# A change to a kernel

A Trainium2 kernel in Tile for eight cores. Each change is traced through the code before it is run; then its result is given, and at the end why.

## The inputs

From the reference program:

~~~python
kernel_name = 'mk_audio_tower_d1_tok_audfeat1024_r4_69e794'
~~~

The reference program's inputs, by name, type and shape, before any split over the cores:

~~~text
x: bfloat16 [32, 750, 256]
L0_tok_h0: bfloat16 [8]
L0_attn_Wk: bfloat16 [256, 256]
L0_attn_Wr: bfloat16 [256, 256]
L0_attn_Wo: bfloat16 [256, 256]
L0_attn_time_decay: bfloat16 [256]
L0_attn_time_first: bfloat16 [256]
L0_ffn_router_w: bfloat16 [256, 8]
L0_ffn_router_b: bfloat16 [8]
L0_ffn_W1: bfloat16 [8, 256, 1024]
L0_ffn_b1: bfloat16 [8, 1024]
L0_ffn_W2: bfloat16 [8, 1024, 256]
L0_ffn_b2: bfloat16 [8, 256]
~~~

## The kernel

This version passes the check below.

~~~python
import contextlib
from concourse import mybir
import concourse.bass as bass
from concourse.replica_groups import get_cc_xor_peer_info
F32 = mybir.dt.float32
BF = mybir.dt.bfloat16
I32 = mybir.dt.int32
U32 = mybir.dt.uint32
AF = mybir.ActivationFunctionType
OP = mybir.AluOpType
AX = mybir.AxisListType
NEG = -1e38
EPS = 1e-5
NOV = 5
ND = 5
KB = 2
NA = 4
NST = 2
P = 128
ZROW = P * (8 + NOV)
TW = 37
WW = 128 + TW + 128
def input_shard_spec():
    return {"x": (("core_a", "core_b", "hbm"), None, None)}
def kernel(tc, ins, outs):
    nc = tc.nc
    x, out = ins["x"], outs[0]
    V, S, G, T = nc.vector, nc.scalar, nc.gpsimd, nc.tensor
    stt = V.scalar_tensor_tensor
    with contextlib.ExitStack() as es:
        cst = es.enter_context(tc.sbuf_pool(name="cst", bufs=1))
        wk = es.enter_context(tc.sbuf_pool(name="wk", bufs=2))
        ps = es.enter_context(tc.psum_pool(name="ps", bufs=1))
        dr = es.enter_context(tc.tile_pool(name="dr", bufs=1, space=bass.MemoryType.DRAM))
        def psum(tag, shape, dt=F32, bufs=2):
            return ps.tile(shape, dt, tag=tag, name=tag, bufs=bufs)
        def sb(name, shape, dt=F32):
            return cst.tile(shape, dt, name=name)
        def tmp(name, shape, dt=F32, bufs=2):
            return wk.tile(shape, dt, tag=name, name=name, bufs=bufs)
        S.add_instruction(mybir.InstLoadActFuncSet(name=nc.get_next_instruction_name(), act_func_set_id=6))
        h0b = sb("h0b", [P, 8], BF)
        nc.sync.dma_start(out=h0b[:], in_=ins["L0_tok_h0"][None, :].to_broadcast([P, 8]))
        xs = sb("xs", [P, 4, 6, 256], BF)
        def load_x(eng, b):
            eng.dma_start(out=xs[:, b, 0:5, :], in_=x[b, 0:640, :].rearrange("(k p) c -> p k c", p=P))
            eng.dma_start(out=xs[0:110, b, 5, :], in_=x[b, 640:750, :])
        load_x(nc.scalar, 0)
        load_x(nc.sync, 1)
        wnat = sb("wnat", [P, 3, 2, 256], BF)
        for i, n in enumerate(["L0_attn_Wk", "L0_attn_Wr", "L0_attn_Wo"]):
            (nc.scalar if i == 0 else nc.sync).dma_start(out=wnat[:, i], in_=ins[n][:, :].rearrange("(k p) c -> p k c", p=P))
        tdn = sb("tdn", [4, P], BF)
        for i, n in enumerate(["L0_attn_time_decay", "L0_attn_time_first"]):
            nc.scalar.dma_start(out=tdn[2 * i:2 * i + 2, :], in_=ins[n].rearrange("(k p) -> k p", p=P))
        load_x(nc.sync, 2)
        load_x(nc.sync, 3)
        rw = sb("rw", [P, 2, 8], BF)
        nc.sync.dma_start(out=rw[:], in_=ins["L0_ffn_router_w"][:, :].rearrange("(k p) e -> p k e", p=P))
        rb = sb("rb", [P, 8], BF)
        nc.sync.dma_start(out=rb[:], in_=ins["L0_ffn_router_b"][None, :].to_broadcast([P, 8]))
        b1n = sb("b1n", [64, P], BF)
        nc.sync.dma_start(out=b1n[:], in_=ins["L0_ffn_b1"][:, :].rearrange("e (k p) -> (e k) p", p=P))
        b2 = sb("b2", [8, 256], BF)
        nc.sync.dma_start(out=b2[:], in_=ins["L0_ffn_b2"][:, :])
        w1 = sb("w1", [P, 8, 2, 1024], BF)
        w2 = sb("w2", [P, 8, 8, 256], BF)
        for e in range(8):
            nc.sync.dma_start(out=w1[:, e], in_=ins["L0_ffn_W1"][e].rearrange("(k p) f -> p k f", p=P))
            nc.sync.dma_start(out=w2[:, e], in_=ins["L0_ffn_W2"][e].rearrange("(k p) d -> p k d", p=P))
        every1 = sb("every", [P, 8, 3, 256], BF)
        V.memset(every1[:, 0:4], 0.0)
        zero = sb("zero", [P, 512], BF)
        V.memset(zero[:], 0.0)
        acc_ps = [[psum("h", [P, 2, 256], bufs=4) for _ in range(2)] for _ in range(2)]
        for _ in range(3):
            for t in acc_ps[0] + acc_ps[1]:
                T.matmul(t[:], lhsT=zero[:, 0:P], rhs=zero[:], start=True, stop=True, skip_group_check=True)
        eq = sb("eq", [P, TW, 22], BF)
        G.memset(eq[:], 1.0)
        G.affine_select(out=eq[:], in_=eq[:], compare_op=OP.is_equal, fill=0.0, base=18,
                        pattern=[[-4, TW], [-1, 22]], channel_multiplier=1)
        ident = sb("ident", [P, P], BF)
        G.memset(ident[:], 1.0)
        G.affine_select(out=ident[:], in_=ident[:], compare_op=OP.is_equal, fill=0.0, base=0,
                        pattern=[[-1, P]], channel_multiplier=1)
        hpad = sb("hpad", [P, 36])
        V.memset(hpad[:], 0.0)
        wide = sb("wide", [P, 3, WW], BF)
        G.memset(wide[:, :, 0:128], 0.0)
        G.memset(wide[:, :, 128 + 29:WW], 0.0)
        V.tensor_copy(hpad[:, 14:22], h0b[:])
        prod = sb("prod", [P, 22, 8])
        hrev = sb("hrev", [P, 8])
        V.tensor_copy(hrev[:], h0b[:, ::-1])
        hsh = bass.AP(tensor=hpad[:].tensor, offset=hpad[:].offset, ap=[list(hpad[:].ap[0]), [1, 22], [2, 8]])
        V.tensor_tensor(out=prod[:], in0=hsh, in1=hrev[:, None, :].to_broadcast([P, 22, 8]), op=OP.mult)
        gt_ = sb("gt_", [P, 7, 22], BF)
        with nc.allow_low_precision("conv taps go to bf16"):
            def taps(k, a, b):
                V.tensor_reduce(out=gt_[:, k], in_=prod[:, :, a:b], axis=AX.X, op=OP.add)
            taps(0, 0, 8)
            tp = sb("tp", [P, TW, 22], BF)
            V.tensor_tensor(out=tp[:], in0=eq[:], in1=gt_[:, 0:1, :].to_broadcast([P, TW, 22]), op=OP.mult)
            V.tensor_reduce(out=wide[:, 1, 128:128 + TW], in_=tp[:], axis=AX.X, op=OP.add)
            V.tensor_copy(wide[:, 0, 131:128 + TW], wide[:, 1, 131:128 + TW])
            V.tensor_copy(wide[:, 2, 128:128 + 29], wide[:, 1, 128:128 + 29])
            for k, col, w_, rng in ((0, 0, 0, ((0, 2), (0, 4), (0, 6))), (1, 29, 2, ((2, 8), (4, 8), (6, 8)))):
                for m, (a, b) in enumerate(rng):
                    taps(1 + 3 * k + m, a, b)
                tq = sb(f"tq{k}", [P, 3, 22], BF)
                V.tensor_tensor(out=tq[:], in0=eq[:, col:col + 3, :], in1=gt_[:, 1 + 3 * k:4 + 3 * k], op=OP.mult)
                V.tensor_reduce(out=wide[:, w_, 128 + col:131 + col], in_=tq[:], axis=AX.X, op=OP.add)
        wT = sb("wT", [P, 4, 2, 256], BF)
        for i in range(3):
            pt = psum("H", [P, 2, 2, P], BF)
            for a in range(2):
                for b in range(2):
                    T.transpose(pt[:, b, a], wnat[:, i, a, b * P:(b + 1) * P], ident[:])
            S.copy(wT[:, i].rearrange("p b (a q) -> p b a q", a=2), pt[:])
            if i == 0:
                V.tensor_scalar(out=wT[:, 3].rearrange("p b (a q) -> p b a q", a=2), in0=pt[:], scalar1=-1.0, scalar2=None, op0=OP.mult)
        pt = psum("mm", [P, 4], BF, 1)
        T.transpose(pt[:], tdn[:], ident[0:4, 0:4])
        tdu = sb("tdu", [P, 4])
        S.copy(tdu[:], pt[:])
        w = sb("w", [P, 2])
        uw = sb("uw", [P, 2])
        S.activation(w[:], tdu[:, 0:2], AF.Exp)
        V.tensor_scalar(out=w[:], in0=w[:], scalar1=-1.0, scalar2=None, op0=OP.mult)
        V.tensor_add(uw[:], w[:], tdu[:, 2:4])
        w3 = sb("w3", [P, 3, 2], BF)
        wrest = sb("wrest", [P, 2])
        V.tensor_copy(w3[:, 0], w[:])
        V.tensor_sub(wrest[:], w[:], w3[:, 0])
        V.tensor_copy(w3[:, 1], wrest[:])
        V.tensor_sub(wrest[:], wrest[:], w3[:, 1])
        V.tensor_copy(w3[:, 2], wrest[:])
        wrow = sb("wrow", [3, 2, P], BF)
        pt = psum("mm", [3, 2, P], BF, 1)
        for ht in range(2):
            T.transpose(pt[:, ht], w3[:, :, ht], ident[:])
        S.copy(wrow[:], pt[:])
        ones3 = sb("ones3", [3, 2, 191], BF)
        G.memset(ones3[:], 1.0)
        nuw = sb("nuw", [P, 2])
        V.tensor_scalar(out=nuw[:], in0=uw[:], scalar1=-1.0, scalar2=None, op0=OP.mult)
        zf = sb("zf", [P, 1])
        V.memset(zf[:], 0.0)
        epst = sb("epst", [P, 1])
        V.memset(epst[:], EPS)
        axs, bxs = [], []
        for hf in range(2):
            for lst, nm, v, dt in ((axs, "ax", 0.0, BF), (bxs, "bx", 0.0, BF)):
                t = sb(f"{nm}{hf}", [P, 2, 2, 194], dt)
                G.memset(t[:, :, :, 0:1], v)
                lst.append(t)
        iota1 = sb("iota1", [P, P], BF)
        G.iota(iota1[:], pattern=[[1, P]], base=1, channel_multiplier=0, allow_small_or_imprecise_dtypes=True)
        iota8 = sb("iota8", [P, 8])
        G.iota(iota8[:], pattern=[[1, 8]], base=0, channel_multiplier=0, allow_small_or_imprecise_dtypes=True)
        rowb = sb("rowb", [P, 8])
        G.iota(rowb[:], pattern=[[128, 8]], base=-1, channel_multiplier=0, allow_small_or_imprecise_dtypes=True)
        early = sb("early", [P, 8])
        G.memset(early[:], 0.0)
        G.memset(early[:, 0:ND], 1.0)
        ones = sb("ones", [P, P], BF)
        G.memset(ones[:], 1.0)
        tri = sb("tri", [P, P], BF)
        G.affine_select(out=tri[:], in_=ones[:], compare_op=OP.is_gt, fill=0.0, base=0,
                        pattern=[[1, P]], channel_multiplier=-1)
        jcol = sb("jcol", [P, NOV, 8])
        G.iota(jcol[:], pattern=[[1, NOV], [0, 8]], base=0, channel_multiplier=0, allow_small_or_imprecise_dtypes=True)
        b1f = sb("b1f", [P, 8, 8])
        nb1 = sb("nb1", [P, 8, 8])
        b1m = sb("b1m", [P, 8, 4, 8], BF)
        b2c = sb("b2c", [8, 256], BF)
        G.memset(b1m[:], 0.0)
        pt = psum("mm", [P, 64], BF, 1)
        T.transpose(pt[:], b1n[:], ident[0:64, 0:64])
        S.copy(b1f[:].rearrange("p e k -> p (e k)"), pt[:])
        G.tensor_scalar(out=nb1[:], in0=b1f[:], scalar1=-1.0, scalar2=None, op0=OP.mult)
        for e in range(8):
            G.tensor_copy(b1m[:, e, :, e], b1f[:, e, 0:4])
        def bias_setup():
            pc = psum("H", [8, 256])
            for e in range(8):
                for f in range(4):
                    T.matmul(pc[:], lhsT=b1m[:, e, f, :], rhs=w2[:, e, f, :], start=e == 0 and f == 0, stop=e == 7 and f == 3)
            V.tensor_add(b2c[:], pc[:], b2[:])
        WIN = [
            [(0, kb, 0) for kb in (1, 2, 3, 0)],
            [(0, 3, 128), (0, 4, 128), (1, 1, -64), (1, 0, -64), (0, 5, 128)],
            [(1, kb, 64) for kb in range(1, 6)],
        ]
        def mma(dst, lhsT, rhs):
            T.matmul(dst, lhsT=lhsT, rhs=rhs, start=False, stop=True, skip_group_check=True)
        def conv(hf, dst, i):
            for b, kb, t0 in WIN[i]:
                K = 110 if kb == 5 else P
                off = 128 + t0 - 32 * kb
                mma(dst, wide[0:K, 0 if kb == 0 else (2 if kb == 5 else 1), off:off + 128], xs[0:K, 2 * hf + b, kb, :])
        last = {}
        def layernorm(hp):
            st = tmp("st", [P, 3, 6])
            mv = tmp("mv", [P, 3, 2])
            for i in range(3):
                V.bn_stats(out=st[:, i], in_=hp[i])
                V.bn_aggr(out=mv[:, i], in_=st[:, i])
            rs = tmp("rs", [P, 3])
            S.activation(rs[:], mv[:, :, 1], AF.Ln, bias=epst[:])
            S.activation(rs[:], rs[:], AF.Exp, scale=-0.5)
            nm = tmp("nm", [P, 3])
            stt(out=nm[:], in0=mv[:, :, 0], scalar=-1.0, in1=rs[:], op0=OP.mult, op1=OP.mult)
            xn = [tmp(f"xn{i}", [P, 256], BF) for i in range(3)]
            for i in range(3):
                if i == 2:
                    V.tensor_scalar(out=xn[i][:], in0=hp[i], scalar1=rs[:, i:i + 1], scalar2=nm[:, i:i + 1], op0=OP.mult, op1=OP.add)
                else:
                    last["act"] = S.activation(xn[i][:], hp[i], AF.Identity, bias=nm[:, i:i + 1], scale=rs[:, i:i + 1])
            return xn
        def transp(xn, tag, bank="mm"):
            xT = tmp(tag, [P, 2, 384], BF)
            for c in range(2):
                pt = psum(bank, [P, 3, P], BF, 1)
                for i in range(3):
                    T.transpose(pt[:, i], xn[i][:, c * P:(c + 1) * P], ident[:])
                if c:
                    S.copy(xT[:, c], pt[:])
                else:
                    V.tensor_copy(xT[:, c], pt[:])
            return xT
        yd = [dr.tile([ZROW + 1, 256], BF, name=f"yd{hf}") for hf in range(2)]
        xd = [nc.dram_tensor(f"xd{hf}", [ZROW, 256], BF) for hf in range(2)]
        for t, lo, n in ((xd[0], NA, 8 + NOV - NA), (xd[1], NA, 8 + NOV - NA)):
            nc.sync.dma_start(out=t[lo * P:(lo + n) * P, :].rearrange("(n p) c -> p n c", p=P), in_=zero[:, None, 0:256].to_broadcast([P, n, 256]))
        G.dma_start(out=yd[1][ZROW:ZROW + 1, :], in_=zero[0:1, 0:256])
        mine = [[sb(f"mine{hf}{i}", [P, 256], BF) for i in range(3)] for hf in range(2)]
        every = [xs[:].rearrange("p b (a i) c -> p (b a) i c", a=2), every1[:]]
        state = [None, None]
        def front(hf):
            acc = acc_ps[hf]
            hp = [acc[0][:, 0], acc[0][:, 1], acc[1][:, 0]]
            for i in range(3):
                conv(hf, hp[i], i)
            xn = layernorm(hp)
            xT = transp(xn, f"xT{hf}", "m" if hf else "mm")
            def t4(nm, dt=BF):
                return tmp(f"{nm}{hf}", [P, 2, 2, 192], dt, 1)
            v, er, e2, s1, s2, ev, n1, dn = (t4(n) for n in ("v", "er", "e2", "s1", "s2", "ev", "n1", "dn"))
            nd, m1 = (t4(n, F32) for n in ("nd", "m1"))
            m2, sa, sc = (tmp(n, [P, 2, 2, 192], F32, 1) for n in ("m2", "sa", "sc"))
            er1 = er
            xb = xT[:].rearrange("p c (b t) -> p c b t", b=2)
            def proj(j, ht, tag, bufs):
                pt = psum(tag, [P, 2, 192], bufs=bufs)
                for c in range(2):
                    T.matmul(pt[:], lhsT=wT[:, j, c, ht * P:(ht + 1) * P], rhs=xT[:, c, :], start=c == 0, stop=c == 1)
                return pt
            G.memset(nd[:, :, :, 0:1], NEG)
            for ht in range(2):
                pt = psum("H" if hf == 0 else "m", [P, 2, 191], bufs=2 if hf == 0 else 1)
                col = slice(ht * P, (ht + 1) * P)
                for c in range(2):
                    T.matmul(pt[:], lhsT=wT[:, 0, c, col], rhs=xb[:, c, :, 0:191], start=c == 0, stop=False)
                    T.matmul(pt[:], lhsT=wT[:, 3, c, col], rhs=xb[:, c, :, 1:192], start=False, stop=False)
                T.matmul(pt[:], lhsT=wrow[:, ht], rhs=ones3[:], start=False, stop=True)
                for b in range(2):
                    V.tensor_tensor_scan(out=nd[:, ht, b, 1:192], data0=zf[:].to_broadcast([P, 191]), data1=pt[:, b],
                                         initial=0.0, op0=OP.max, op1=OP.add)
            for ht in range(2):
                pt = proj(1, ht, "m" if hf or ht == 0 else "mm", 1)
                S.copy(v[:, ht], pt[:])
                S.activation(er[:, ht], pt[:], AF.Exp, scale=-1.0)
                G.tensor_scalar(out=er1[:, ht], in0=er[:, ht], scalar1=1.0, scalar2=None, op0=OP.add)
            state[hf] = dict(hp=hp, acc=acc)
            def wkv():
                wkv_body(hf, v, er, e2, s1, s2, ev, n1, dn, nd, m1, m2, sa, sc)
            state[hf]["wkv"] = wkv
        def wkv_body(hf, v, er, e2, s1, s2, ev, n1, dn, nd, m1, m2, sa, sc):
            ax, bx = axs[hf], bxs[hf]
            e1, n2, o, er1 = m1, er, s2, er
            D = er
            for ht in range(2):
                if hf == 0:
                    V.tensor_scalar(out=m1[:, ht], in0=nd[:, ht], scalar1=0.0, scalar2=-1.0, op0=OP.min, op1=OP.mult)
                else:
                    S.activation(m1[:, ht], nd[:, ht], AF.Relu, scale=-1.0)
                (G if hf or ht else V).tensor_scalar(out=m2[:, ht], in0=nd[:, ht], scalar1=0.0, scalar2=None, op0=OP.max)
                S.activation(e1[:, ht], m1[:, ht], AF.Exp, scale=-1.0)
                S.activation(e2[:, ht], m2[:, ht], AF.Exp, scale=-1.0)
                S.activation(sc[:, ht], nd[:, ht], AF.Relu, bias=nuw[:, ht:ht + 1])
                S.activation(sa[:, ht], nd[:, ht], AF.Relu, bias=uw[:, ht:ht + 1], scale=-1.0)
                S.activation(s2[:, ht], sc[:, ht], AF.Exp, scale=-1.0)
                S.activation(s1[:, ht], sa[:, ht], AF.Exp, scale=-1.0)
            for ht in range(2):
                (G if hf or ht else V).tensor_tensor(out=ev[:, ht], in0=e2[:, ht], in1=v[:, ht], op=OP.mult)
                G.tensor_tensor(out=n1[:, ht], in0=s2[:, ht], in1=v[:, ht], op=OP.mult)
                for b in range(2):
                    V.tensor_tensor_scan(out=bx[:, ht, b, 1:193], data0=e1[:, ht, b], data1=e2[:, ht, b],
                                         initial=0.0, op0=OP.mult, op1=OP.add)
                V.tensor_tensor(out=dn[:, ht], in0=s1[:, ht], in1=bx[:, ht, :, 0:192], op=OP.mult)
                V.tensor_tensor(out=dn[:, ht], in0=dn[:, ht], in1=s2[:, ht], op=OP.add)
                V.tensor_tensor(out=D[:, ht], in0=er1[:, ht], in1=dn[:, ht], op=OP.mult)
                S.activation(sa[:, ht], D[:, ht], AF.Ln)
                S.activation(dn[:, ht], sa[:, ht], AF.Exp, scale=-1.0)
                for b in range(2):
                    V.tensor_tensor_scan(out=ax[:, ht, b, 1:193], data0=e1[:, ht, b], data1=ev[:, ht, b],
                                         initial=0.0, op0=OP.mult, op1=OP.add)
                V.tensor_tensor(out=n2[:, ht], in0=s1[:, ht], in1=ax[:, ht, :, 0:192], op=OP.mult)
                V.tensor_tensor(out=n1[:, ht], in0=n1[:, ht], in1=n2[:, ht], op=OP.add)
                V.tensor_tensor(out=o[:, ht], in0=n1[:, ht], in1=dn[:, ht], op=OP.mult)
            state[hf]["of"] = o[:].rearrange("p a b t -> p a (b t)")
        def route(hf):
            hp, acc, of = (state[hf][k] for k in ("hp", "acc", "of"))
            spare = acc[1][:, 1]
            for i in range(3):
                for ht in range(2):
                    mma(hp[i], of[:, ht, i * P:(i + 1) * P], wT[:, 2, ht, :])
            xn2 = layernorm(hp)
            x2T = transp(xn2, f"xT{hf}")
            lg = tmp("lg", [P, 3, 8])
            mx = tmp("mx", [P, 3, 8])
            ix = tmp("ix", [P, 3, 8], U32)
            ptl = spare[:, 0:24].rearrange("p (i e) -> p i e", e=8)
            for i in range(3):
                for c in range(2):
                    mma(ptl[:, i], x2T[:, c, i * P:(i + 1) * P], rw[:, c, :])
            V.tensor_add(lg[:], ptl, rb[:, None, :].to_broadcast([P, 3, 8]))
            for i in range(3):
                V.max(out=mx[:, i], in_=lg[:, i])
                V.max_index(out=ix[:, i], in_max=mx[:, i], in_values=lg[:, i])
            gt = tmp("gt", [P, 2, 3])
            V.tensor_sub(gt[:, 1], mx[:, :, 1], mx[:, :, 0])
            S.activation(gt[:, 1], gt[:, 1], AF.Exp)
            ixf = tmp("ixf", [P, 3, 2])
            V.tensor_copy(ixf[:], ix[:, :, 0:2])
            M12 = tmp("M12", [P, 2, 3, 8])
            for k in range(2):
                V.tensor_tensor(out=M12[:, k], in0=iota8[:, None, :].to_broadcast([P, 3, 8]),
                                in1=ixf[:, :, k:k + 1].to_broadcast([P, 3, 8]), op=OP.is_equal)
            M = tmp("M", [P, 3, 8], BF)
            V.tensor_add(M[:], M12[:, 0], M12[:, 1])
            ppos = spare[:, 32:64].rearrange("p (i e) -> p i e", e=8)
            for i in range(3):
                for j in range(i + 1):
                    mma(ppos[:, i], tri[:] if j == i else ones[:], M[:, j])
            for j in range(3):
                mma(ppos[:, 3], ones[:], M[:, j])
            pos1 = tmp("pos1", [P, 4, 8])
            last[f"pos{hf}"] = stt(out=pos1[:, 0:3], in0=ppos[:, 0:3], scalar=1.0, in1=M[:], op0=OP.add, op1=OP.mult)
            V.tensor_copy(pos1[:, 3], ppos[:, 3])
            V.tensor_scalar(out=gt[:, 0], in0=gt[:, 1], scalar1=1.0, scalar2=None, op0=OP.add)
            V.reciprocal(gt[:, 0], gt[:, 0])
            V.tensor_mul(gt[:, 1], gt[:, 1], gt[:, 0])
            comb = tmp("comb", [P, 3, 8])
            t2 = tmp("t2", [P, 3, 8])
            for k, dst in ((0, comb), (1, t2)):
                G.tensor_tensor(out=dst[:], in0=M12[:, k], in1=gt[:, k, :, None].to_broadcast([P, 3, 8]), op=OP.mult)
            G.tensor_tensor(out=comb[:], in0=comb[:], in1=t2[:], op=OP.add)
            combb = tmp("combb", [P, 3, 8], BF)
            G.tensor_copy(combb[:], comb[:])
            ov = tmp("ov", [P, 8])
            V.tensor_scalar(out=ov[:], in0=pos1[:, 3], scalar1=256.0, scalar2=None, op0=OP.is_gt)
            stt(out=ov[:], in0=pos1[:, 3], scalar=128.0, in1=ov[:], op0=OP.is_gt, op1=OP.add)
            inc = tmp("inc", [P, 8])
            V.tensor_tensor_scan(out=inc[:], data0=ov[:], data1=ov[:], initial=0.0, op0=OP.add, op1=OP.bypass)
            exs = tmp("exs", [P, 8])
            V.tensor_sub(exs[:], inc[:], ov[:])
            V.tensor_scalar(out=exs[:], in0=exs[:], scalar1=128.0, scalar2=-128.0, op0=OP.mult, op1=OP.add)
            po = tmp("po", [P, 3, 8])
            V.tensor_add(po[:], pos1[:, 0:3], exs[:, None, :].to_broadcast([P, 3, 8]))
            stt(out=po[:], in0=pos1[:, 0:3], scalar=128.0, in1=po[:], op0=OP.is_gt, op1=OP.mult)
            sl = tmp("sl", [P, 2, 3])
            for k in range(2):
                V.tensor_mul(t2[:], po[:], M12[:, k])
                V.tensor_reduce(out=sl[:, k], in_=t2[:], axis=AX.X, op=OP.add)
            ecmp = tmp("ecmp", [P, NOV, 8])
            V.tensor_tensor(out=ecmp[:], in0=inc[:, None, :].to_broadcast([P, NOV, 8]), in1=jcol[:], op=OP.is_le)
            ej = tmp("ej", [P, NOV + 1])
            V.tensor_reduce(out=ej[:, 0:NOV], in_=ecmp[:], axis=AX.X, op=OP.add)
            V.tensor_scalar(out=ej[:, 0:NOV], in0=ej[:, 0:NOV], scalar1=7.0, scalar2=None, op0=OP.min)
            V.tensor_copy(ej[:, NOV:], inc[:, 7:8])
            eji = tmp("eji", [P, NOV + 1], I32)
            V.tensor_copy(eji[:], ej[:])
            over = tmp("over", [P, 3, 8])
            row = tmp("row", [P, 3, 8])
            idx = tmp("idx", [P, 2, 3], I32)
            idf = tmp("idf", [P, 2, 3])
            ex2 = tmp("ex2", [P, 8])
            stt(out=ex2[:], in0=exs[:], scalar=1023.0, in1=rowb[:], op0=OP.add, op1=OP.subtract)
            stt(out=over[:], in0=pos1[:, 0:3], scalar=128.0, in1=ex2[:, None, :].to_broadcast([P, 3, 8]), op0=OP.is_gt, op1=OP.mult)
            V.tensor_add(over[:], over[:], pos1[:, 0:3])
            V.tensor_add(row[:], over[:], rowb[:, None, :].to_broadcast([P, 3, 8]))
            t3 = tmp("t3", [P, 2, 3, 8])
            def pick(dst):
                V.tensor_tensor(out=t3[:], in0=M12[:], in1=row[:, None].to_broadcast([P, 2, 3, 8]), op=OP.mult)
                V.tensor_reduce(out=idf[:], in_=t3[:], axis=AX.X, op=OP.add)
                V.tensor_copy(dst[:], idf[:])
            pick(idx)
            fidx = idx
            sent = []
            for i in range(3):
                for k in range(2):
                    sent.append(G.indirect_dma_start(out=xd[hf][:, :], out_offset=bass.IndirectOffsetOnAxis(ap=idx[:, k, i:i + 1], axis=0),
                                         in_=xn2[i][:], in_offset=None, bounds_check=ZROW - 1, oob_is_err=False))
            for a in range(6):
                for b in range(a):
                    tc.declare_no_dep(sent[a].ins, sent[b].ins, reason="no two choices share a row")
            if hf == 1:
                fidx = tmp("fidx", [P, 2, 3], I32)
                stt(out=over[:], in0=pos1[:, 0:3], scalar=128.0, in1=early[:, None, :].to_broadcast([P, 3, 8]), op0=OP.is_le, op1=OP.mult)
                stt(out=row[:], in0=row[:], scalar=-float(ZROW), in1=over[:], op0=OP.add, op1=OP.mult)
                V.tensor_scalar(out=row[:], in0=row[:], scalar1=float(ZROW), scalar2=None, op0=OP.add)
                pick(fidx)
            lo, n = NA, 8 - NA + NOV
            xdl = tmp("xdl", [P, 8 - NA + NOV, 256], BF)
            for q in range(0, n, 3):
                m = min(3, n - q)
                nc.sync.dma_start(out=xdl[:, q:q + m], in_=xd[hf][(lo + q) * P:(lo + q + m) * P, :].rearrange("(e p) c -> p e c", p=P))
            state[hf] = dict(xdl=xdl, acc=hp, xn2=xn2, pos1=pos1, comb=comb, combb=combb, sl=sl, ej=ej, eji=eji, M12=M12, gt=gt, idx=fidx)
        def spread(src):
            px = psum("mm", [P, 2, P], BF, bufs=1)
            for c in range(2):
                T.transpose(px[:, c], src[:, c * P:(c + 1) * P], ident[:])
            xg = tmp("xg", [P, 2, P], BF, 3)
            S.copy(xg[:], px[:])
            return xg
        def gather(hf, st, Pm):
            px = psum("mm", [P, 2, P], bufs=1)
            for c in range(2):
                for i in range(3):
                    T.matmul(px[:, c], lhsT=st["xn2"][i][:, c * P:(c + 1) * P], rhs=Pm[:, i], start=i == 0, stop=i == 2)
            xg = tmp("xg", [P, 2, P], BF, 3)
            S.copy(xg[:], px[:])
            return xg
        def layer1(xg, W1, bias, nbias):
            hT = tmp("hT", [P, 8, P], BF, 3)
            for q in range(2):
                pt = psum("H", [P, 4, P])
                for f in range(4):
                    for c in range(2):
                        T.matmul(pt[:, f], lhsT=W1(c, q * 4 + f), rhs=xg[:, c], start=c == 0, stop=c == 1)
                if q == 0:
                    last["dve"] = V.tensor_tensor(out=hT[:, 0:4], in0=pt[:], in1=nbias[:, 0:4, None].to_broadcast([P, 4, P]), op=OP.max)
                else:
                    for f in range(4):
                        S.activation(hT[:, 4 + f], pt[:, f], AF.Relu, bias=bias[:, 4 + f:5 + f])
            return hT
        def layer2(hf, st, Pm, hT, W2, row):
            py = psum("m", [P, 256], bufs=1)
            for f in range(8):
                last["pe"] = T.matmul(py[:], lhsT=hT[:, f], rhs=W2(f), start=f == 0, stop=f == 7)
            y = tmp("ysb", [P, 256], BF, 3)
            if row is not None:
                (V.tensor_copy if hf else S.copy)(y[:], py[:])
                nc.sync.dma_start(out=yd[hf][row:row + P, :], in_=y[:])
                return
            pg = psum("mm", [P, 3, P], BF, 1)
            for i in range(3):
                T.transpose(pg[:, i], Pm[:, i], ident[:])
            gT = tmp("gT", [P, 3, P], BF)
            S.copy(gT[:], pg[:])
            V.tensor_copy(y[:], py[:])
            for i in range(3):
                mma(st["acc"][i], gT[:, i], y[:])
        def fetch(hf, st):
            yg = wnat
            for i in range(3):
                for k in range(2):
                    G.indirect_dma_start(out=yg[:, i, k], out_offset=None, in_=yd[hf][:, :],
                                         in_offset=bass.IndirectOffsetOnAxis(ap=st["idx"][:, k, i:i + 1], axis=0))
            st["yg"] = yg
        def blend(st):
            t0 = tmp("t0", [P, 3, 256], BF, 1)
            yg, gt = st["yg"], st["gt"]
            for i in range(3):
                V.tensor_scalar(out=t0[:, i], in0=yg[:, i, 0], scalar1=gt[:, 0, i:i + 1], scalar2=None, op0=OP.mult)
                stt(out=t0[:, i], in0=yg[:, i, 1], scalar=gt[:, 1, i:i + 1], in1=t0[:, i], op0=OP.mult, op1=OP.add)
            return t0
        def add_fetched(st, t0):
            for i in range(3):
                mma(st["acc"][i], ident[:], t0[:, i])
        def rare(hf, flag):
            with tc.If(flag > NST, preferred_fallthrough_block=False):
                for j in range(NST, NOV):
                    rare_tile(hf, j)
        def rare_tile(hf, j):
            st = state[hf]
            px = psum("mm", [P, 2, P], BF, 1)
            for c in range(2):
                T.transpose(px[:, c], st["xdl"][:, 8 - NA + j, c * P:(c + 1) * P], ident[:])
            xg = tmp("rxg", [P, 2, P], BF, 1)
            V.tensor_copy(xg[:], px[:])
            Pm, bj = overflow_in(st, j, True, "r", 1)
            ev_ = T.value_load(st["eji"][0:1, j:j + 1], min_val=0, max_val=7)
            hT = tmp("rhT", [P, 8, P], BF, 1)
            for q in range(2):
                pt = psum("mm", [P, 4, P], F32, 1)
                for f in range(4):
                    for c in range(2):
                        T.matmul(pt[:, f], lhsT=w1[:, bass.ds(ev_, 1), c, (q * 4 + f) * P:(q * 4 + f + 1) * P].rearrange("p a f -> p (a f)"),
                                 rhs=xg[:, c], start=c == 0, stop=c == 1)
                if q == 0:
                    V.tensor_tensor(out=hT[:, 0:4], in0=pt[:], in1=bj[:, 1, 0:4, None].to_broadcast([P, 4, P]), op=OP.max)
                else:
                    for f in range(4):
                        V.tensor_scalar(out=hT[:, 4 + f], in0=pt[:, f], scalar1=bj[:, 0, 4 + f:5 + f], scalar2=0.0, op0=OP.add, op1=OP.max)
            py = psum("mm", [P, 256], F32, 1)
            for f in range(8):
                T.matmul(py[:], lhsT=hT[:, f], rhs=w2[:, bass.ds(ev_, 1), f, :].rearrange("p a f -> p (a f)"), start=f == 0, stop=f == 7)
            y = tmp("rysb", [P, 256], BF, 1)
            V.tensor_copy(y[:], py[:])
            pg = psum("mm", [P, 3, P], BF, 1)
            for i in range(3):
                T.transpose(pg[:, i], Pm[:, i], ident[:])
            gT = tmp("rgT", [P, 3, P], BF, 1)
            V.tensor_copy(gT[:], pg[:])
            for i in range(3):
                mma(st["acc"][i], gT[:, i], y[:])
        def overflow_in(st, j, by_matmul, pre="", bufs=2):
            eng = V if pre else G
            oh = tmp(pre + "oh", [P, 8], F32, bufs)
            eng.tensor_scalar(out=oh[:], in0=iota8[:], scalar1=st["ej"][:, j:j + 1], scalar2=None, op0=OP.is_equal)
            Pm = None
            if by_matmul:
                Pm = tmp(pre + "Pm", [P, 3, P], BF, 1 if pre else 3)
                sj = tmp(pre + "sj", [P, 2, 3], F32, bufs)
                eng.tensor_scalar(out=sj[:], in0=st["sl"][:], scalar1=-128.0 * j, scalar2=None, op0=OP.add)
                for i in range(3):
                    tb = tmp(pre + "tb", [P, 2, P], BF, bufs)
                    for k in range(2):
                        V.tensor_scalar(out=tb[:, k], in0=iota1[:], scalar1=sj[:, k, i:i + 1], scalar2=st["gt"][:, k, i:i + 1],
                                        op0=OP.is_equal, op1=OP.mult)
                    V.tensor_tensor(out=Pm[:, i], in0=tb[:, 0], in1=tb[:, 1], op=OP.add)
            bt = tmp(pre + "bt", [P, 8, 8], F32, bufs)
            eng.tensor_tensor(out=bt[:], in0=b1f[:].rearrange("p e f -> p f e"), in1=oh[:, None, :].to_broadcast([P, 8, 8]), op=OP.mult)
            bj = tmp(pre + "bj", [P, 2, 8], F32, bufs)
            V.tensor_reduce(out=bj[:, 0], in_=bt[:], axis=AX.X, op=OP.add)
            V.tensor_scalar(out=bj[:, 1], in0=bj[:, 0], scalar1=-1.0, scalar2=None, op0=OP.mult)
            return Pm, bj
        def moe(hf):
            st = state[hf]
            acc, pos1, comb, combb, eji = (st[k] for k in ("acc", "pos1", "comb", "combb", "eji"))
            nd_ = 8 if hf == 0 else ND
            def onehot(e, gated):
                Pm = tmp("Pm", [P, 3, P], BF, 3)
                for i in range(3):
                    gate = dict(scalar2=comb[:, i, e:e + 1], op1=OP.mult) if gated else dict(scalar2=None)
                    V.tensor_scalar(out=Pm[:, i], in0=iota1[:], scalar1=pos1[:, i, e:e + 1], op0=OP.is_equal, **gate)
                return Pm
            def dynw(j):
                ev_ = T.value_load(eji[0:1, j:j + 1], min_val=0, max_val=7)
                return (lambda c, f: w1[:, bass.ds(ev_, 1), c, f * P:(f + 1) * P].rearrange("p a f -> p (a f)"),
                        lambda f: w2[:, bass.ds(ev_, 1), f, :].rearrange("p a f -> p (a f)"))
            def static(e):
                src = st["xdl"][:, e - NA] if e >= NA else None
                return lambda: (src, onehot(e, src is not None) if src is None or e >= nd_ else None, lambda c, f: w1[:, e, c, f * P:(f + 1) * P],
                                lambda f: w2[:, e, f, :], b1f[:, e], nb1[:, e], e * P if e < nd_ else None)
            def dynamic(j):
                def make():
                    Pm, bj = overflow_in(st, j, hf == 1)
                    d1, d2 = dynw(j)
                    return st["xdl"][:, 8 - NA + j], Pm, d1, d2, bj[:, 0], bj[:, 1], (8 + j) * P if hf == 0 else None
                return make
            def pipeline(makers, after=()):
                n = len(makers)
                ts, xg, hT = [None] * n, [None] * n, [None] * n
                def start(e):
                    ts[e] = makers[e]()
                    xg[e] = gather(hf, st, ts[e][1]) if ts[e][0] is None else spread(ts[e][0])
                for e in range(min(2, n)):
                    start(e)
                for e in range(n + 1):
                    if e < n:
                        hT[e] = layer1(xg[e], ts[e][2], ts[e][4], ts[e][5])
                        if e + 2 < n:
                            start(e + 2)
                    if e:
                        layer2(hf, st, ts[e - 1][1], hT[e - 1], ts[e - 1][3], ts[e - 1][6])
                        if e in after:
                            after[e]()
                    yield
            def bias_out():
                ptc = psum("mm", [8, 3, P], BF, 1)
                for i in range(3):
                    T.transpose(ptc[:, i], combb[:, i], ident[:])
                ct = tmp("ct", [8, 3, P], BF)
                S.copy(ct[:], ptc[:])
                for i in range(3):
                    mma(acc[i], ct[:, i], b2c[:])
            after = {3: bias_out}
            if hf == 1:
                def fetch_early():
                    fetch(0, state[0])
                def fetch_late():
                    fetch(1, st)
                after[1] = fetch_early
                def finish_early():
                    with tc.issue_after(last["dve"].ins):
                        state[0]["t0"] = blend(state[0])
                        finish(0)
                def blend_late():
                    with tc.issue_after(last["dve"].ins):
                        st["t0"] = blend(st)
                def add_late():
                    with tc.issue_after(last["pe"].ins):
                        add_fetched(st, st["t0"])
                after[5] = finish_early
                after[ND + 1] = fetch_late
                after[8] = blend_late
                after[9] = add_late
            yield from pipeline([static(e) for e in range(8)] + [dynamic(j) for j in range(NST)], after)
            if hf == 1:
                finish(1)
        def finish(hf):
            st = state[hf]
            for i in range(3):
                if hf == 0:
                    V.tensor_tensor(out=mine[hf][i][:], in0=st["acc"][i], in1=st["t0"][:, i], op=OP.add)
                elif i == 2:
                    V.tensor_copy(mine[hf][i][:], st["acc"][i])
                else:
                    S.copy(mine[hf][i][:], st["acc"][i])
        slots = [every[hf].rearrange("p r i c -> p r (i c)") for hf in range(2)]
        def exchange(cc, hf):
            for arm in tc.SwitchCoreId([mybir.EngineType.Pool], n=256):
                rank = arm.logical % 8
                if rank:
                    to = get_cc_xor_peer_info(arm.logical, rank, node_id_4=arm.node_id_4)
                    for i in range(3):
                        cc.remote_dma(every[hf][:, rank, i, :], mine[hf][i][:], remote_sem=cc.sems[hf], pid=to.peer_pid,
                                      routing_id=to.peer_routing_id, dma_engine_mask=to.peer_dma_mask)
                else:
                    if hf == 0:
                        cc.wait_entry_barrier(synchronizes=slots)
                    n = 3 * sum(get_cc_xor_peer_info(arm.logical + r, r, node_id_4=arm.node_id_4).peer_dma_mask.bit_count()
                            for r in range(1, 8))
                    cc.wait_inc(cc.sems[hf], n, acquire=[slots[hf]])
            dst = out[:, :, :].rearrange("b t c -> (b t) c").rearrange("(r h i p) c -> h p r i c", h=2, p=P, i=3)[hf]
            for i in range(3):
                nc.scalar.dma_start(out=dst[:, 0, i, :], in_=mine[hf][i][:])
            for i in range(3):
                (nc.scalar if i == 1 else nc.sync).dma_start(out=dst[:, 1:, i, :], in_=every[hf][:, 1:, i, :])
        front(0)
        state[0]["wkv"]()
        front(1)
        G.memset(xs[96:P, :, 5, :], 0.0)
        G.memset(every1[:, 4:8], 0.0)
        route(0)
        act0 = last["act"]
        bias_setup()
        for t, _ in enumerate(moe(0)):
            if t == KB:
                state[1]["wkv"]()
                route(1)
        with tc.collective(replica_groups=[list(range(8))], shared_outs=slots, sems=2) as cc:
            for t, _ in enumerate(moe(1)):
                if t in (3, 4):
                    rare(t // 4, nc.values_load(state[t // 4]["eji"][0:1, NOV:NOV + 1], engines=[mybir.EngineType.PE, mybir.EngineType.DVE], min_val=0, max_val=NOV))
                if t == 6:
                    exchange(cc, 0)
            exchange(cc, 1)
~~~

## The check

Each version is built for the chip and then run in the instruction-level simulator with its race detector on. The run must end, and the outputs must be finite and agree with the reference within bounds. A version can fail by a data race, a semaphore race, a deadlock, NaN or inf, wrong values, a read of memory that it has not written, or a refusal by the build. The simulator fills memory that was never written with NaN and refuses most reads of bytes that still belong to an earlier tile. Tile gives a tile its slot at its first write; tiles of one tag take their slots in the order in which the code first writes them, while other ready work may be reordered; a deadlock over slots is found when the kernel is built. The race detector takes semaphore waits and drains, with what follows from them, as order. Queue order serves between TensorE's matmuls and transposes, except in the row-tile case below; on another engine it does not order a compute instruction's write after an earlier compute instruction's read, whatever the distance. It also counts as data races, when nothing orders them, two engines on one PSUM bank and 32-partition quadrant, reads included; two matmuls from different row tiles of one tiling mode into one bank and quadrant; and two Pool instructions in which different Q7 cores both read or both write the same 16 partitions, the cores being counted from each operand's start partition. A wait on an engine's compute instruction covers its earlier compute instructions. Most reads of SBUF or PSUM bytes last written under another tensor's name are refused, padding included.

## Change 1, to the kernel above

~~~diff
--- before.py
+++ after.py
@@ -15,7 +15,7 @@
 ND = 5
 KB = 2
 NA = 4
-NST = 2
+NST = 0
 P = 128
 ZROW = P * (8 + NOV)
 TW = 37
~~~

### Trace

1. The diff has one hunk: `NST = 2` becomes `NST = 0`. `NST` is read in two places: `rare` (the condition `flag > NST` and `range(NST, NOV)`) and the maker list in `moe` (`[dynamic(j) for j in range(NST)]`). Indirectly touched: the trip count of `pipeline`, the `after` keys, rows `(8 + j) * P` of `yd[0]`, and tags `oh`, `bt`, `bj`, `sj`, `tb`. No new shape, operand or semaphore appears.

2. Maker list. Before, 8 static plus 2 dynamic gave n = 10, and `for e in range(n + 1)` ran e = 0..10. Now n = 8 and e runs 0..8. First trip, e = 0: `layer1` of 0, `start(2)`, no `layer2`. Middle trip, e = 4: `layer1(4)`, `start(6)`, `layer2` of 3. Last trip, e = 8: `e < n` is false, only `layer2` of 7, then the hook for 8. The generator yields 9 times, t = 0..8.

3. Do the outer loops still meet their values of t? `t == KB` is 2, `t in (3, 4)` and `t == 6` all lie in 0..8. So `route(1)`, both `rare` calls and `exchange(cc, 0)` are still issued, and `finish(1)` follows the last yield, ahead of `exchange(cc, 1)`. That question closes.

4. Hooks for hf = 1: keys 1 `fetch_early`, 3 `bias_out`, 5 `finish_early`, 6 (`ND + 1`) `fetch_late`, 8 `blend_late`, 9 `add_late`. The guard is `if e in after: after[e]()` with e at most 8. Key 9 is never reached, so `add_fetched(st, st["t0"])` is never traced for half 1.

5. Does another path bring that sum in? `finish(hf)` adds `st["t0"]` only under `if hf == 0`. For hf = 1 it copies `st["acc"][i]` alone. `static(e)` passes row `e * P` when `e < nd_`, with `nd_ = ND = 5`, so experts 0..4 of half 1 store `y` to `yd[1]` and return from `layer2` before the `mma` into `acc`. Their results reach the output only through `fetch_late`, `blend_late` and `add_late`. The blend is computed and then dropped. Every token of half 1 routed to experts 0..4 loses that gated contribution, five of eight experts, on every core.

6. Rows of `yd[0]`. `idx` for half 0 sends an overflowing choice to row `(8 + j) * P` and beyond. Those rows were written by `dynamic(j)`, with j = 0, 1; now nothing writes them. `rare_tile` adds to `acc` and stores nothing in `yd`. If some expert has over 128 of half 0's tokens on a core, `fetch(0)` gathers unwritten rows, which the simulator fills with NaN. Whether this happens depends on drawn inputs: 384 tokens with two choices average 96 per expert. The lines do not decide it.

7. The `If` is entered when `flag > 0`, covering j = 0..4. For half 1, `fidx` points early experts' overflow and late experts at `ZROW`, which is zeroed by the Pool DMA, and `rare_tile` uses gated `Pm`, so overflow there is still counted by `acc`. Its psum tag `mm` and its `r`-prefixed tags were already used by the former trips 2..4.

8. Slots and order. Tags `oh`, `bt`, `bj` simply lose users. `t0` has one buffer: state 0's tile is read in `finish(0)` at e = 5, before the late tile is written at e = 8; the late tile has no reader after `blend`, which leaves nothing waiting on it. `fetch_late` at e = 6 follows `layer2` of 0..5, so rows 0..4 of `yd[1]` are stored earlier in the code, and Tile orders the gather after those DMAs. No cycle appears.

9. Hardware checks: no new operand exists. The final copies of `acc` still follow the half's matmuls through Tile's tracking, which the Trainium skill's PSUM page requires for engines sharing a bank and quadrant. Removing `add_late` removes writes, and creates no unordered pair.

10. Weighing. The skipped `add_late` is certain on any schedule and any data, and yields finite but wrong half-1 outputs. The unwritten `yd[0]` rows would give NaN sooner, but only where half 0 overflows. The forecast is wrong values, with NaN as the alternative.

Verdict before the run: it gives wrong values (chance of passing: 2 in 100).

### Result

The version produced NaN or inf.

~~~text
concourse.bass_interp.WorkerFailure: Worker process crashed during simulation: 1 (exit code 1), 2 (exit code 1), 3 (exit code 1), 4 (exit code 1), 5 (exit code 1), 6 (exit code 1), 7 (exit code 1), 8 (exit code 1)
Worker 1 raised bass_rust.NonfiniteError: yd0_294 has 3328 nan elements, 10.15625% of the runs that the gather moves
(The other workers' errors are in this exception's `raised`, and on stderr.)
~~~

## Trying a fix

The message names yd0_294: a gather from yd[0] moved 3328 NaN elements, 10.15625% of the 128 x 256 it moves, so 13 rows of 256. Step 6 found this: with NST = 0 nothing stores rows (8 + j) * P. Step 4 found the other fault, add_late under the unreachable key 9. Half 0 therefore needs the redirection to a zeroed ZROW, since rare_tile already adds its overflow.

~~~diff
--- before.py
+++ after.py
@@ -235,5 +235,6 @@
         for t, lo, n in ((xd[0], NA, 8 + NOV - NA), (xd[1], NA, 8 + NOV - NA)):
             nc.sync.dma_start(out=t[lo * P:(lo + n) * P, :].rearrange("(n p) c -> p n c", p=P), in_=zero[:, None, 0:256].to_broadcast([P, n, 256]))
-        G.dma_start(out=yd[1][ZROW:ZROW + 1, :], in_=zero[0:1, 0:256])
+        for t in yd:
+            G.dma_start(out=t[ZROW:ZROW + 1, :], in_=zero[0:1, 0:256])
         mine = [[sb(f"mine{hf}{i}", [P, 256], BF) for i in range(3)] for hf in range(2)]
         every = [xs[:].rearrange("p b (a i) c -> p (b a) i c", a=2), every1[:]]
@@ -399,5 +400,4 @@
                 V.tensor_copy(dst[:], idf[:])
             pick(idx)
-            fidx = idx
             sent = []
             for i in range(3):
@@ -408,10 +408,10 @@
                 for b in range(a):
                     tc.declare_no_dep(sent[a].ins, sent[b].ins, reason="no two choices share a row")
-            if hf == 1:
-                fidx = tmp("fidx", [P, 2, 3], I32)
-                stt(out=over[:], in0=pos1[:, 0:3], scalar=128.0, in1=early[:, None, :].to_broadcast([P, 3, 8]), op0=OP.is_le, op1=OP.mult)
-                stt(out=row[:], in0=row[:], scalar=-float(ZROW), in1=over[:], op0=OP.add, op1=OP.mult)
-                V.tensor_scalar(out=row[:], in0=row[:], scalar1=float(ZROW), scalar2=None, op0=OP.add)
-                pick(fidx)
+            fidx = tmp("fidx", [P, 2, 3], I32)
+            kept = early if hf else ones
+            stt(out=over[:], in0=pos1[:, 0:3], scalar=128.0, in1=kept[:, None, 0:8].to_broadcast([P, 3, 8]), op0=OP.is_le, op1=OP.mult)
+            stt(out=row[:], in0=row[:], scalar=-float(ZROW), in1=over[:], op0=OP.add, op1=OP.mult)
+            V.tensor_scalar(out=row[:], in0=row[:], scalar1=float(ZROW), scalar2=None, op0=OP.add)
+            pick(fidx)
             lo, n = NA, 8 - NA + NOV
             xdl = tmp("xdl", [P, 8 - NA + NOV, 256], BF)
@@ -609,6 +609,6 @@
                 after[5] = finish_early
                 after[ND + 1] = fetch_late
-                after[8] = blend_late
-                after[9] = add_late
+                after[7] = blend_late
+                after[8] = add_late
             yield from pipeline([static(e) for e in range(8)] + [dynamic(j) for j in range(NST)], after)
             if hf == 1:
~~~

Half 0 now gathers only rows 0 to 1023, all stored by its eight static experts, or the zeroed ZROW. rare(0) adds overflow at t = 3, ahead of finish(0) at e = 5. Keys 7 and 8 are both reached, so half 1 regains its early experts before finish(1). No tag gains a buffer. The main risk is the If body, entered now for any overflow and not shown to have run before; its tiles and engines are tracked as usual. Chance of passing: 83 in 100.

The patched version passed the check.

The pass confirms the patch as a whole. No run tested the `yd[0]` redirection or the moved keys 7 and 8 alone, and the patched version was not run on a chip. The patch cures both faults and keeps `NST = 0`. It gives up a nonzero `NST`: `dynamic(j)` would still store half 0's overflow at `(8 + j) * P`, while `fidx` now points to `ZROW`, so that branch needs mending too.

## Why change 1 failed

Every row that an index names must be stored before the gather reads it; the rule comes from the check. For half 0, `dynamic(0)` and `dynamic(1)` had stored the first two overflow tiles. A hook must likewise have a key that `e` reaches, which n = 10 had given key 9.

A chip is harmed too, by the code: `blend` multiplies the fetched rows by `gt` and `finish(0)` adds them to the output, so whatever DRAM held there enters the result (not run).

The trace in hindsight. Step 6 reached the cause but left it open: "The lines do not decide it." It set an average of 96 tokens per expert against 128 and assumed, without checking, that overflow was uncertain enough to rank below the lost sum. Step 10 admitted that NaN would come sooner, yet ranked by certainty.

The printed kernel pointed the other way. It always ran two dynamic tiles per half and called only the later ones `rare`, which suggests that one or two overflow tiles are ordinary. Eight workers with separate token shards make one overflow likelier still. `fetch_early` runs at e = 1 of `moe(1)`, long before key 9 is missed.

The missing `add_late` of steps 4 and 5 is real in the code, but it has no part in the NaN of the message, and no run showed it alone. The patched version does not have this fault: `blend_late` is at key 7 and `add_late` at key 8, the last that e reaches. Step 5 also overstates it: "Every token" of half 1 routed to experts 0..4 should be every choice at position 128 or lower, since step 7 shows that the rest pass through `rare_tile`.

To carry over. When a change lowers the count of tiles that always run, check that every row a later gather may index is still stored, because a fallback that adds into an accumulator leaves those rows unwritten. Check too that every hook's key is still reached. Treat the passing kernel's always-run overflow tiles as a sign that overflow is ordinary.
